# Reordered kernel prologue: dense weights loaded and reduced in quarters, context spreading shared by the scalar and vector engines, weight splitting moved earlier

A Trainium2 kernel in raw Bass, reviewed for correctness before it was run.

## The reference

~~~python
import numpy as np
import jax
import jax.numpy as jnp
def _softmax(x, axis=-1):
    return jax.nn.softmax(x, axis=axis)
def _gelu(x):
    return jax.nn.gelu(x, approximate=True)
def _silu(x):
    return jax.nn.silu(x)
def _sigmoid(x):
    return jax.nn.sigmoid(x)
def _layernorm(x, axis=-1, eps=1e-05):
    m = jnp.mean(x, axis=axis, keepdims=True)
    v = jnp.var(x, axis=axis, keepdims=True)
    return (x - m) / jnp.sqrt(v + eps)
def _scatter_add(tgt, idx, src, axis=0):
    return tgt.at[idx].add(src)
def _segment_sum(src, seg, n):
    return jax.ops.segment_sum(src, seg, n)
kernel_name = 'mk_adaln_ffn_d1_seqx_r4_39654d'
def setup_inputs(seed: int=0):
    np.random.seed(seed)
    _w = jnp.asarray
    def _rec_inputs():
        import jax
        import jax.numpy as jnp
        _rk = jax.random.key(seed)
        x = -0.000125 + 0.9999 * jax.random.normal(jax.random.fold_in(_rk, 1), (64, 64, 1024), jnp.float32)
        _lenS = 64 - jax.random.randint(jax.random.fold_in(_rk, 7), (64,), 0, max(1, 64 // 4) + 1, jnp.int32)
        _lenS2 = 64 - jax.random.randint(jax.random.fold_in(_rk, 8), (64,), 0, max(1, 64 // 4) + 1, jnp.int32)
        cond_128 = 0.0061147 + 1.02565 * jax.random.normal(jax.random.fold_in(_rk, 11), (64, 128), jnp.float32)
        fside_S_0 = -0.022604 + 0.987366 * jax.random.normal(jax.random.fold_in(_rk, 12), (64,), jnp.float32)
        return (x, cond_128, fside_S_0)
    x, cond_128, fside_S_0 = _rec_inputs()
    def _L0_cond_setup():
        import jax, jax.numpy as jnp
        import numpy as np
        from jax import lax
        N, C_IN, L = (32, 64, 1024)
        C_OUT, K, GROUPS = (64, 9, 4)
        C_DIM, PAD, STRIDE = (128, 4, 1)
        key = jax.random.key(seed)
        k1, k2, k3, k4, k5 = jax.random.split(key, 5)
        x = jax.random.normal(k1, (N, C_IN, L), dtype=jnp.float32)
        c = jax.random.normal(k2, (N, C_DIM), dtype=jnp.float32)
        weight = jax.random.normal(k3, (C_OUT, C_IN // GROUPS, K), dtype=jnp.float32)
        c_weight = jax.random.normal(k4, (C_OUT, C_DIM), dtype=jnp.float32)
        bias = jax.random.normal(k5, (C_OUT,), dtype=jnp.float32)
        return {'x': x, 'c': c, 'weight': weight, 'c_weight': c_weight, 'bias': bias}
    _L0_cond_all = _L0_cond_setup()
    _L0_cond_in = {k: v for k, v in _L0_cond_all.items() if k in ('weight', 'c_weight')}
    del _L0_cond_all
    def _L0_ffn_setup():
        import jax, jax.numpy as jnp
        import numpy as np
        def _fake_quant(x, bits, axis):
            bound = float(2 ** (bits - 1) - 1)
            absmax = jax.lax.stop_gradient(jnp.max(jnp.abs(x), axis=axis, keepdims=True))
            scale = absmax / bound
            scale = jnp.where(scale == 0.0, jnp.ones_like(scale), scale)
            s = x / scale
            clipped = jnp.clip(s, -bound, bound)
            rounded = clipped + jax.lax.stop_gradient(jnp.round(clipped) - clipped)
            return rounded * scale
        key = jax.random.key(seed)
        k1, k2, k3 = jax.random.split(key, 3)
        B, S, D, F = (4, 512, 1024, 1024)
        x = jax.random.normal(k1, (B, S, D), dtype=jnp.float32)
        kernel = jax.random.normal(k2, (D, F), dtype=jnp.float32) / np.sqrt(D)
        bias = jax.random.normal(k3, (F,), dtype=jnp.float32) * 0.01
        return {'x': x, 'kernel': kernel, 'bias': bias}
    _L0_ffn_all = _L0_ffn_setup()
    _L0_ffn_in = {k: v for k, v in _L0_ffn_all.items() if k in ('kernel', 'bias')}
    del _L0_ffn_all
    return {'x': x, 'cond_128': cond_128, 'fside_S_0': fside_S_0, 'L0_cond_weight': _L0_cond_in['weight'], 'L0_cond_c_weight': _L0_cond_in['c_weight'], 'L0_ffn_kernel': _L0_ffn_in['kernel'], 'L0_ffn_bias': _L0_ffn_in['bias']}
def reference(x, cond_128, fside_S_0, L0_cond_weight, L0_cond_c_weight, L0_ffn_kernel, L0_ffn_bias):
    import jax
    import jax.numpy as jnp
    def _L0_cond_ref(x, c, weight, c_weight, bias):
        import jax, jax.numpy as jnp
        import numpy as np
        from jax import lax
        N, C_IN, L = (32, 64, 1024)
        C_OUT, K, GROUPS = (64, 9, 4)
        C_DIM, PAD, STRIDE = (128, 4, 1)
        out = lax.conv_general_dilated(x, weight, window_strides=(STRIDE,), padding=[(PAD, PAD)], dimension_numbers=('NCH', 'OIH', 'NCH'), feature_group_count=GROUPS)
        ctx = jnp.einsum('nd,od->no', c, c_weight)
        out = out + ctx[:, :, None] + bias[None, :, None]
        return out
    def _L0_ffn_ref(x, kernel, bias):
        import jax, jax.numpy as jnp
        import numpy as np
        def _fake_quant(x, bits, axis):
            bound = float(2 ** (bits - 1) - 1)
            absmax = jax.lax.stop_gradient(jnp.max(jnp.abs(x), axis=axis, keepdims=True))
            scale = absmax / bound
            scale = jnp.where(scale == 0.0, jnp.ones_like(scale), scale)
            s = x / scale
            clipped = jnp.clip(s, -bound, bound)
            rounded = clipped + jax.lax.stop_gradient(jnp.round(clipped) - clipped)
            return rounded * scale
        xq = _fake_quant(x, bits=8, axis=-1)
        kq = _fake_quant(kernel, bits=8, axis=0)
        y = jnp.einsum('bsd,df->bsf', xq, kq)
        bq16 = _fake_quant(bias, bits=16, axis=-1)
        y = y + bq16[None, None, :]
        out = _fake_quant(y, bits=8, axis=-1)
        return out
    x = x + _L0_ffn_ref(_L0_cond_ref(x, cond_128, L0_cond_weight, L0_cond_c_weight, fside_S_0), L0_ffn_kernel, L0_ffn_bias)
    return x
_drawn_inputs = setup_inputs
def setup_inputs(seed=0):
    import zlib
    import numpy as np
    out = dict(_drawn_inputs(seed))
    spreads = {}
    factors = {'L0_ffn_bias': 52.705}
    for name, (base, spread) in spreads.items():
        noise = np.random.default_rng([zlib.crc32(name.encode()), seed]).standard_normal(out[name].shape)
        drawn = base * np.exp(spread * noise) if base else spread * noise
        out[name] = jnp.asarray(drawn.astype(out[name].dtype))
    for name, factor in factors.items():
        out[name] = (out[name] * factor).astype(out[name].dtype)
    return out
~~~

## The kernel before

This version passed the check below.

~~~python
from contextlib import ExitStack
import concourse.bass as bass
from concourse import mybir
ALU = mybir.AluOpType
ACT = mybir.ActivationFunctionType
F32 = mybir.dt.float32
F32R = mybir.dt.float32r
BF16 = mybir.dt.bfloat16
I16 = mybir.dt.int16
AX_X = mybir.AxisListType.X
P = 128
N, C, L = 64, 64, 1024
GROUPS, TAPS, C_DIM = 4, 9, 128
CG = C // GROUPS
Q = P // CG
BLOCKS = L // Q
WIN = BLOCKS + 1
PAD = TAPS // 2
TILES = N * C // P
NG = 2 * GROUPS
F = 1024
HALF = 512
PARTS = 3
CK = PARTS * TILES
TINY = 2.0 ** -126
DENSE = 4
LEVELS = DENSE + 1
SUM = DENSE + 2
STORE = SUM + 1
UNROLL = 4
RING = 4
def build(nc, xw, xr, wt, cond_t, cw_t, cond_bias, ker, bias, out):
    with ExitStack() as ctx:
        def sb(name, shape, dt):
            return ctx.enter_context(nc.sbuf_tensor(name, shape, dt))
        def ps(name, shape, dt=F32):
            return ctx.enter_context(nc.psum_tensor(name, shape, dt))
        def sem(name):
            return ctx.enter_context(nc.semaphore(name))
        ident = sb("ident", [P, P], F32)
        ident_b = sb("ident_b", [P, P], BF16)
        ones = sb("ones", [P, P], F32)
        warm = sb("warm", [P, 2], F32)
        select = sb("select", [CK, TILES], BF16)
        w_raw = sb("w_raw", [P, 2, Q, GROUPS, CG], F32)
        w_hi = sb("w_hi", [P, 2, GROUPS, Q, CG], F32R)
        w_lo = sb("w_lo", [P, 2, GROUPS, Q, CG], F32R)
        condt = sb("condt", [C_DIM, N], F32)
        cond3 = sb("cond3", [C_DIM, 2, PARTS, TILES], F32)
        cwt = sb("cwt", [C_DIM, C], F32)
        cbias = sb("cbias", [CK, C], F32)
        ctx_f = sb("ctx_f", [CK, 2, C], F32)
        ctx_rest = sb("ctx_rest", [CK, 2, 2, C], F32)
        ctx_part = sb("ctx_part", [CK, PARTS, 2, C], BF16)
        ctx3 = sb("ctx3", [CK, 2, GROUPS, Q, CG], BF16)
        k_raw = sb("k_raw", [P, Q, F], F32)
        k_max = sb("k_max", [P, F], F32)
        k_maxt = sb("k_maxt", [P, Q], F32)
        k_scale = sb("k_scale", [P, Q], F32)
        k_inv = sb("k_inv", [P, Q], F32)
        k_scale_b = sb("k_scale_b", [P, F], F32)
        k_inv_b = sb("k_inv_b", [P, F], F32)
        k_int = sb("k_int", [P, Q, F], I16)
        kq = sb("kq", [P, Q, F], BF16)
        b_row = sb("b_row", [P, F], F32)
        b_stat = sb("b_stat", [P, 4], F32)
        b_int = sb("b_int", [P, F], I16)
        bq = sb("bq", [P, F], F32)
        xwin = sb("xwin", [P, RING, NG * WIN], F32)
        x_hi = sb("x_hi", [P, 2, 2, GROUPS, WIN], F32R)
        x_lo = sb("x_lo", [P, 2, 2, GROUPS, WIN], F32R)
        col_max = sb("col_max", [P, 2, NG], F32)
        row_max = sb("row_max", [NG, 2, CG], F32)
        scale_s = sb("scale_s", [NG, 2, CG], F32)
        inv_s = sb("inv_s", [NG, 2, CG], F32)
        inv_q = sb("inv_q", [NG, 2, Q, CG], F32)
        scale_d = sb("scale_d", [NG, 2, NG, CG], F32)
        spread = sb("spread", [P, UNROLL, NG + 1], F32)
        a_int = sb("a_int", [P, 2, NG * BLOCKS], I16)
        a_lev = sb("a_lev", [P, 2, NG * BLOCKS], BF16)
        a_t = sb("a_t", [P, RING, Q, NG, CG], BF16)
        y = sb("y", [P, 2, F], F32)
        y_max = sb("y_max", [P, 2], F32)
        y_scale = sb("y_scale", [P, 2], F32)
        y_inv = sb("y_inv", [P, 2], F32)
        y_int = sb("y_int", [P, 2, F], I16)
        xrow = sb("xrow", [P, 2, F], F32)
        o_sb = sb("o_sb", [P, RING, F], F32)
        conv_ps = ps("conv_ps", [P, 2, 2, HALF])
        dense_ps = ps("dense_ps", [P, 2, HALF])
        small_ps = ps("small_ps", [P, HALF])
        turn_ps = ps("turn_ps", [P, NG, P], BF16)
        s = {name: sem(name) for name in (
            "cond_in", "w_in", "b_in", "ones_made", "ident_made", "ident_b_made", "warm_made",
            "select_made", "cond_made",
            "ctx_mm", "ctx_sum", "ctx_p1", "ctx_r1", "ctx_p2", "ctx_r2", "ctx_p3", "ctx_made",
            "w_hi_made", "w_made", "k_max_made", "k_turned", "k_maxt_made", "k_scale_made",
            "k_inv_made", "k_inv_spread", "k_inv_copied", "k_scale_spread", "k_scale_copied",
            "k_rounded", "k_divided", "k_rounded_act", "k_made", "b_max_made", "b_scale_made",
            "b_inv_made", "b_rounded", "b_made",
            "hi_made", "lo_made", "conv_made", "col_max_made", "col_turned", "row_max_made",
            "scale_made", "inv_made", "inv_repeated", "diag_made", "inv_spread", "inv_copied",
            "spread_copied", "a_rounded",
            "a_lev_made", "a_turned", "a_made", "dense_made", "scaled", "biased0", "biased1",
            "y_max_made", "y_scale_made", "y_inv_made", "y_rounded", "y_dequantised", "summed")}
        xwin_in = [sem(f"xwin_in{i}") for i in range(RING)]
        xrow_in = [sem(f"xrow_in{i}") for i in range(2)]
        k_in = [sem(f"k_in{i}") for i in range(2)]
        stored = [sem(f"stored{i}") for i in range(RING)]
        block = ctx.enter_context(nc.Block())
        def wait(eng, name, value):
            if isinstance(value, int) and value <= 0:
                return
            eng.wait_ge(s[name] if isinstance(name, str) else name, value)
        def steps(eng, step, first, last):
            lo = 2 * UNROLL
            hi = TILES - UNROLL
            for k in range(first, lo):
                step(k, k % UNROLL, k // UNROLL)
            with eng.Fori(lo // UNROLL, hi // UNROLL) as turn:
                for ph in range(UNROLL):
                    step(turn * UNROLL + ph, ph, turn)
            for k in range(hi, last):
                step(k, k % UNROLL, k // UNROLL)
        def there(t):
            return not isinstance(t, int) or 0 <= t < TILES
        def first_steps(k, n):
            return isinstance(k, int) and k == n
        def transfers(turn, ph, ahead, ring):
            return turn * (UNROLL // ring) + (ph + ahead) // ring + 1
        def half(h):
            return slice(h * HALF, (h + 1) * HALF)
        k_rows = ker.rearrange("(b q) f -> b q f", q=Q)
        @block.sync
        def _(sp):
            for ch in range(2):
                sp.dma_start(w_raw[:, ch].rearrange("p q g o -> p (q g o)"), wt[ch]
                             ).then_inc(s["w_in"], 16)
            sp.dma_start(xwin[:, 0, :], xw[0]).then_inc(xwin_in[0], 16)
            sp.dma_start(k_raw[:, :, half(0)], k_rows[:, :, half(0)]).then_inc(k_in[0], 16)
            sp.dma_start(xwin[:, 1, :], xw[1]).then_inc(xwin_in[1], 16)
            sp.dma_start(k_raw[:, :, half(1)], k_rows[:, :, half(1)]).then_inc(k_in[1], 16)
            for t in range(2, RING):
                sp.dma_start(xwin[:, t, :], xw[t]).then_inc(xwin_in[t], 16)
            sp.dma_start(b_row[:], bias.partition_broadcast(P)).then_inc(s["b_in"], 16)
            def step(k, ph, turn):
                if there(k + RING - 1) and not first_steps(k, 0):
                    wait(sp, "lo_made", k)
                    at = (ph + RING - 1) % RING
                    sp.dma_start(xwin[:, at, :], xw[k + RING - 1]).then_inc(xwin_in[at], 16)
                if there(k - SUM + 2):
                    wait(sp, "summed", k - SUM + 1)
                    sp.dma_start(xrow[:, ph % 2, :], xr[k - SUM + 2]
                                 ).then_inc(xrow_in[ph % 2], 16)
                if there(k - STORE):
                    wait(sp, "summed", k - STORE + 1)
                    at = (ph - STORE) % RING
                    sp.dma_start(out[k - STORE], o_sb[:, at, :]).then_inc(stored[at], 16)
            steps(sp, step, 0, TILES + STORE)
            for at in range(RING):
                sp.wait_ge(stored[at], 16 * (TILES // RING))
        @block.gpsimd
        def _(pool):
            pool.memset(ones[:], 1.0).then_inc(s["ones_made"], 1)
            pool.wait_ge(s["ones_made"], 1)
            pool.affine_select(out=ident[:], in_=ones[:], compare_op=ALU.is_equal, fill=0.0,
                               base=0, pattern=[[-1, P]], channel_multiplier=1
                               ).then_inc(s["ident_made"], 1)
            def k_divide(h, part):
                pool.wait_ge(s["k_inv_copied"], h + 1)
                for q in range(part * Q // 2 + 1, (part + 1) * Q // 2, 2):
                    pool.tensor_tensor(k_raw[:, q, half(h)], k_raw[:, q, half(h)],
                                       k_inv_b[:, half(h)], ALU.mult).then_inc(s["k_divided"], 1)
            def step(k, ph, turn):
                t = k - SUM
                if there(t):
                    wait(pool, "y_dequantised", t + 1)
                    wait(pool, xrow_in[ph % 2], 16 * transfers(turn, ph, -SUM, 2))
                    o = o_sb[:, (ph - SUM) % RING, :]
                    pool.tensor_tensor(o, o, xrow[:, ph % 2, :], ALU.add).then_inc(s["summed"], 1)
                t = k + 1
                if there(t):
                    wait(pool, "hi_made", t + 1)
                    wait(pool, "conv_made", t - 1)
                    pool.tensor_tensor(x_lo[:, (ph + 1) % 2].rearrange("p n g b -> p (n g b)"),
                                       xwin[:, (ph + 1) % RING, :],
                                       x_hi[:, (ph + 1) % 2].bitcast(F32)
                                       .rearrange("p n g b -> p (n g b)"), ALU.subtract
                                       ).then_inc(s["lo_made"], 1)
                if first_steps(k, 1) or first_steps(k, 2):
                    k_divide(0, k - 1)
                if first_steps(k, 3):
                    k_divide(1, 0)
                    k_divide(1, 1)
                t = k - DENSE
                if there(t):
                    wait(pool, "b_made", 1)
                    wait(pool, "scaled", 2 * t + 1)
                    pool.tensor_tensor(y[:, ph % 2, half(0)], y[:, ph % 2, half(0)],
                                       bq[:, half(0)], ALU.add).then_inc(s["biased0"], 1)
            steps(pool, step, -1, TILES + SUM)
        @block.scalar
        def _(act):
            act.dma_start(condt[:], cond_t).then_inc(s["cond_in"], 16)
            act.dma_start(cwt[:], cw_t).then_inc(s["cond_in"], 16)
            act.dma_start(cbias[:], cond_bias.partition_broadcast(CK)).then_inc(s["cond_in"], 16)
            act.wait_ge(s["ones_made"], 1)
            act.activation(warm[:], ones[:, 0:2], ACT.Copy, scale=ones[:, 2:3]
                           ).then_inc(s["warm_made"], 1)
            act.wait_ge(s["w_in"], 32)
            for ch in range(2):
                act.copy(w_hi[:, ch], w_raw[:, ch].rearrange("p q g o -> p g q o")
                         ).then_inc(s["w_hi_made"], 1)
            def k_inv_copy(h):
                act.wait_ge(s["k_inv_spread"], h + 1)
                act.copy(k_inv_b[:, half(h)], dense_ps[:, h, :]).then_inc(s["k_inv_copied"], 1)
            def k_scale_copy(h):
                act.wait_ge(s["k_scale_spread"], h + 1)
                act.copy(k_scale_b[:, half(h)], dense_ps[:, h, :]
                         ).then_inc(s["k_scale_copied"], 1)
            def k_cast_odd(h, part):
                for i in range(part * Q // 4, (part + 1) * Q // 4):
                    q = 2 * i + 1
                    act.wait_ge(s["k_divided"], h * Q // 2 + i + 1)
                    act.copy(k_int[:, q, half(h)], k_raw[:, q, half(h)]
                             ).then_inc(s["k_rounded_act"], 1)
                    act.wait_ge(s["k_rounded_act"], h * Q // 2 + i + 1)
                    act.copy(kq[:, q, half(h)], k_int[:, q, half(h)]
                             ).then_inc(s["k_made"], 1)
            def k_cast_even(h):
                for i in range(Q // 2):
                    act.wait_ge(s["k_rounded"], h * Q // 2 + i + 1)
                    act.copy(kq[:, 2 * i, half(h)], k_int[:, 2 * i, half(h)]
                             ).then_inc(s["k_made"], 1)
            def bias_levels():
                act.wait_ge(s["b_inv_made"], 1)
                act.activation(b_int[:], b_row[:], ACT.Copy, scale=b_stat[:, 2:3]
                               ).then_inc(s["b_rounded"], 1)
                act.wait_ge(s["b_rounded"], 1)
                act.activation(bq[:], b_int[:], ACT.Copy, scale=b_stat[:, 1:2]
                               ).then_inc(s["b_made"], 1)
            def split_hi(k, ph, turn):
                t = k + 1
                if there(t):
                    wait(act, xwin_in[(ph + 1) % RING], 16 * transfers(turn, ph, 1, RING))
                    wait(act, "conv_made", t - 1)
                    wait(act, "lo_made", t - 1)
                    act.copy(x_hi[:, (ph + 1) % 2].rearrange("p n g b -> p (n g b)"),
                             xwin[:, (ph + 1) % RING, :]).then_inc(s["hi_made"], 1)
            def cast_levels(k, ph):
                t, at = k - 2, ph % 2
                if there(t):
                    wait(act, "a_rounded", t + 1)
                    wait(act, "a_turned", t - 1)
                    act.copy(a_lev[:, at], a_int[:, at]).then_inc(s["a_lev_made"], 1)
            def step(k, ph, turn):
                if isinstance(k, int) and k < DENSE:
                    split_hi(k, ph, turn)
                    cast_levels(k, ph)
                else:
                    cast_levels(k, ph)
                    split_hi(k, ph, turn)
                if first_steps(k, 1) or first_steps(k, 3):
                    k_inv_copy(k // 2)
                t = k - 2
                if there(t):
                    wait(act, "a_turned", t + 1)
                    wait(act, "dense_made", 2 * (t - RING) + 2)
                    act.copy(a_t[:, (ph - 2) % RING].rearrange("b q j o -> b j q o"),
                             turn_ps[:].rearrange("b j (q o) -> b j q o", q=Q)
                             ).then_inc(s["a_made"], 1)
                t, at = k - LEVELS, (ph - LEVELS) % 2
                if there(t):
                    wait(act, "y_dequantised", t - 1)
                    wait(act, "y_inv_made", t + 1)
                    act.activation(y_int[:, at], y[:, at, :], ACT.Copy, scale=y_inv[:, at:at + 1]
                                   ).then_inc(s["y_rounded"], 1)
                    o_at = (ph - LEVELS) % RING
                    wait(act, stored[o_at], 16 * (transfers(turn, ph, -LEVELS, RING) - 1))
                    wait(act, "y_rounded", t + 1)
                    act.activation(o_sb[:, o_at, :], y_int[:, at], ACT.Copy,
                                   scale=y_scale[:, at:at + 1]).then_inc(s["y_dequantised"], 1)
                if first_steps(k, 2):
                    k_scale_copy(0)
                    k_cast_odd(0, 0)
                if first_steps(k, 3):
                    k_cast_odd(0, 1)
                    k_cast_even(0)
                    k_cast_even(1)
                    k_cast_odd(1, 0)
                if first_steps(k, 4):
                    k_scale_copy(1)
                    k_cast_odd(1, 1)
                    bias_levels()
            steps(act, step, -1, TILES + LEVELS)
        @block.tensor
        def _(pe):
            pe.wait_ge(s["cond_made"], 1)
            for ns in range(2):
                mm = pe.matmul(small_ps[0:CK, ns * C:(ns + 1) * C],
                               cond3[:, ns].rearrange("d p t -> d (p t)"), cwt[:],
                               start=True, stop=True)
            mm.then_inc(s["ctx_mm"], 1)
            def conv(t, at, g):
                bank, i = g // 2, g % 2
                if g == 0:
                    wait(pe, "lo_made", t + 1)
                    wait(pe, "a_rounded", t - 1)
                if i == 0:
                    for c in range(4):
                        pe.matmul(conv_ps[:, at, bank, c * BLOCKS:(c + 1) * BLOCKS],
                                  ctx3[:, c % 2, g + c // 2].rearrange("k q o -> k (q o)"),
                                  select[:, bass.ds(t, 1)].to_broadcast([CK, BLOCKS]),
                                  start=(c == 0), stop=False, skip_group_check=True)
                for ch in range(2):
                    for x, w in ((x_lo, w_hi), (x_hi, w_lo), (x_hi, w_hi)):
                        mm = pe.matmul(
                            conv_ps[:, at, bank, 2 * i * BLOCKS:2 * (i + 1) * BLOCKS]
                            .rearrange("p (n b) -> p n b", n=2),
                            w[:, ch, g].rearrange("p q o -> p (q o)"),
                            x[:, at, :, g, ch:ch + BLOCKS],
                            start=False, stop=False, skip_group_check=True)
                if g == GROUPS - 1:
                    mm.then_inc(s["conv_made"], 1)
            def turn_max(t, at):
                wait(pe, "col_max_made", t + 1)
                wait(pe, "spread_copied", t)
                pe.transpose(small_ps[0:NG, 0:P], col_max[:, at], ident[:]
                             ).then_inc(s["col_turned"], 1)
            def spread_scales(t, at):
                wait(pe, "inv_repeated", t + 1)
                pe.matmul(small_ps[:, P:P + NG], inv_q[:, at].rearrange("j q o -> j (q o)"),
                          ident[0:NG, 0:NG], start=True, stop=True)
                pe.transpose(small_ps[:, P + NG:P + 2 * NG],
                             scale_d[:, at].rearrange("j i o -> j (i o)"), ident[0:NG, 0:NG]
                             ).then_inc(s["inv_spread"], 1)
            def turn_levels(t, at):
                wait(pe, "a_lev_made", t + 1)
                wait(pe, "a_made", t)
                for j in range(NG):
                    mm = pe.transpose(turn_ps[:, j, :], a_lev[:, at, j * BLOCKS:(j + 1) * BLOCKS],
                                      ident_b[:])
                mm.then_inc(s["a_turned"], 1)
            def dense(t, at, h):
                if h == 0:
                    wait(pe, "a_made", t + 1)
                wait(pe, "scaled", 2 * t - 1 + h)
                for q in range(Q):
                    mm = pe.matmul(dense_ps[:, h, :], a_t[:, at, q].rearrange("b j o -> b (j o)"),
                                   kq[:, q, half(h)], start=(q == 0), stop=(q == Q - 1))
                mm.then_inc(s["dense_made"], 1)
            tiles_of_half = HALF // P
            def k_turn(h):
                pe.wait_ge(s["k_max_made"], h + 1)
                for j in range(tiles_of_half):
                    mm = pe.transpose(dense_ps[:, h, j * P:(j + 1) * P],
                                      k_max[:, h * HALF + j * P:h * HALF + (j + 1) * P], ident[:])
                mm.then_inc(s["k_turned"], 1)
            def k_spread(h, src, done):
                for j in range(tiles_of_half):
                    f = h * tiles_of_half + j
                    mm = pe.matmul(dense_ps[:, h, j * P:(j + 1) * P],
                                   src[:, f:f + 1].to_broadcast([P, P]), ident[:],
                                   start=True, stop=True)
                mm.then_inc(s[done], 1)
            def k_spread_inv(h):
                pe.wait_ge(s["k_inv_made"], h + 1)
                k_spread(h, k_inv, "k_inv_spread")
            def k_spread_scale(h):
                pe.wait_ge(s["k_inv_copied"], h + 1)
                k_spread(h, k_scale, "k_scale_spread")
            pe.wait_ge(s["ident_b_made"], 1)
            pe.wait_ge(s["w_made"], 1)
            pe.wait_ge(s["ctx_made"], 1)
            def step(k, ph, turn):
                at, before = ph % 2, (ph - 1) % 2
                if there(k):
                    conv(k, at, 0)
                if there(k - 1):
                    turn_max(k - 1, before)
                if there(k):
                    conv(k, at, 1)
                if first_steps(k, 1) or first_steps(k, 3):
                    k_spread_inv(k // 2)
                if first_steps(k, 2) or first_steps(k, 4):
                    k_spread_scale(k // 2 - 1)
                if first_steps(k, 2):
                    k_turn(1)
                if there(k - 2):
                    turn_levels(k - 2, at)
                if there(k):
                    conv(k, at, 2)
                    conv(k, at, 3)
                if first_steps(k, 0):
                    k_turn(0)
                if there(k - 1):
                    spread_scales(k - 1, before)
                if first_steps(k, DENSE):
                    pe.wait_ge(s["k_made"], Q)
                if there(k - DENSE):
                    dense(k - DENSE, (ph - DENSE) % RING, 0)
                    if first_steps(k, DENSE):
                        pe.wait_ge(s["k_made"], 2 * Q)
                    dense(k - DENSE, (ph - DENSE) % RING, 1)
            steps(pe, step, 0, TILES + DENSE)
        @block.vector
        def _(dve):
            dve.wait_ge(s["ident_made"], 1)
            dve.tensor_copy(ident_b[:], ident[:]).then_inc(s["ident_b_made"], 1)
            for part in range(PARTS):
                rows = slice(part * TILES, (part + 1) * TILES)
                dve.tensor_copy(select[rows, :], ident[rows, rows]).then_inc(s["select_made"], 1)
            dve.wait_ge(s["cond_in"], 48)
            dve.tensor_copy(cond3[:], condt[:].rearrange("d (t n) -> d n t", n=2).unsqueeze(2)
                            .to_broadcast([C_DIM, 2, PARTS, TILES])).then_inc(s["cond_made"], 1)
            dve.wait_ge(s["ctx_mm"], 1)
            dve.tensor_tensor(ctx_f[:], small_ps[0:CK, 0:2 * C].rearrange("k (n c) -> k n c", n=2),
                              cbias[:].unsqueeze(1).to_broadcast([CK, 2, C]), ALU.add
                              ).then_inc(s["ctx_sum"], 1)
            dve.wait_ge(s["ctx_sum"], 1)
            dve.tensor_copy(ctx_part[:, 0], ctx_f[:]).then_inc(s["ctx_p1"], 1)
            dve.wait_ge(s["ctx_p1"], 1)
            dve.tensor_tensor(ctx_rest[:, 0], ctx_f[:], ctx_part[:, 0], ALU.subtract
                              ).then_inc(s["ctx_r1"], 1)
            dve.wait_ge(s["ctx_r1"], 1)
            dve.tensor_copy(ctx_part[:, 1], ctx_rest[:, 0]).then_inc(s["ctx_p2"], 1)
            dve.wait_ge(s["ctx_p2"], 1)
            dve.tensor_tensor(ctx_rest[:, 1], ctx_rest[:, 0], ctx_part[:, 1], ALU.subtract
                              ).then_inc(s["ctx_r2"], 1)
            dve.wait_ge(s["ctx_r2"], 1)
            dve.tensor_copy(ctx_part[:, 2], ctx_rest[:, 1]).then_inc(s["ctx_p3"], 1)
            dve.wait_ge(s["ctx_p3"], 1)
            dve.wait_ge(s["select_made"], PARTS)
            for part in range(PARTS):
                rows = slice(part * TILES, (part + 1) * TILES)
                for ns in range(2):
                    ins = dve.tensor_copy(
                        ctx3[rows, ns], ctx_part[rows, part, ns]
                        .rearrange("k (g o) -> k g o", g=GROUPS).unsqueeze(2)
                        .to_broadcast([TILES, GROUPS, Q, CG]))
            ins.then_inc(s["ctx_made"], 1)
            dve.wait_ge(s["w_hi_made"], 2)
            for ch in range(2):
                ins = dve.tensor_tensor(w_lo[:, ch], w_raw[:, ch].rearrange("p q g o -> p g q o"),
                                        w_hi[:, ch].bitcast(F32), ALU.subtract)
            ins.then_inc(s["w_made"], 1)
            tiles_of_half = HALF // P
            def k_maxima(h):
                dve.wait_ge(k_in[h], 16)
                dve.tensor_reduce(k_max[:, half(h)],
                                  k_raw[:, :, half(h)].rearrange("p q f -> p f q"), AX_X, ALU.max,
                                  apply_absolute_value=True).then_inc(s["k_max_made"], 1)
            def k_scales(h):
                cols = slice(h * tiles_of_half, (h + 1) * tiles_of_half)
                dve.wait_ge(s["k_turned"], h + 1)
                dve.tensor_reduce(k_maxt[:, cols],
                                  dense_ps[:, h, :].rearrange("p (j b) -> p j b", b=P),
                                  AX_X, ALU.max).then_inc(s["k_maxt_made"], 1)
                dve.wait_ge(s["k_maxt_made"], h + 1)
                dve.tensor_scalar(k_scale[:, cols], k_maxt[:, cols], 1.0 / 127, TINY, ALU.mult,
                                  ALU.max).then_inc(s["k_scale_made"], 1)
                dve.wait_ge(s["k_scale_made"], h + 1)
                dve.reciprocal(k_inv[:, cols], k_scale[:, cols]).then_inc(s["k_inv_made"], 1)
            def k_round(h):
                dve.wait_ge(s["k_inv_copied"], h + 1)
                for i in range(Q // 2):
                    dve.tensor_tensor(k_int[:, 2 * i, half(h)], k_raw[:, 2 * i, half(h)],
                                      k_inv_b[:, half(h)], ALU.mult
                                      ).then_inc(s["k_rounded"], 1)
            def bias_scale():
                dve.wait_ge(s["b_in"], 16)
                dve.tensor_reduce(b_stat[:, 0:1], b_row[:], AX_X, ALU.max,
                                  apply_absolute_value=True).then_inc(s["b_max_made"], 1)
                dve.wait_ge(s["b_max_made"], 1)
                dve.tensor_scalar(b_stat[:, 1:2], b_stat[:, 0:1], 1.0 / 32767, TINY, ALU.mult,
                                  ALU.max).then_inc(s["b_scale_made"], 1)
                dve.wait_ge(s["b_scale_made"], 1)
                dve.reciprocal(b_stat[:, 2:3], b_stat[:, 1:2]).then_inc(s["b_inv_made"], 1)
            def scale_half(t, at, ring_at, h):
                wait(dve, "dense_made", 2 * t + h + 1)
                wait(dve, "y_rounded", t - 1)
                if first_steps(t, 0):
                    dve.wait_ge(s["k_scale_copied"], 2)
                dve.scalar_tensor_tensor(out=y[:, at, half(h)], in0=dense_ps[:, h, :],
                                         scalar=spread[:, ring_at, NG:NG + 1],
                                         in1=k_scale_b[:, half(h)],
                                         op0=ALU.mult, op1=ALU.mult).then_inc(s["scaled"], 1)
            def step(k, ph, turn):
                t, at = k - 1, (ph - 1) % 2
                late, late_at = k - LEVELS, (ph - LEVELS) % 2
                m = slice(late_at, late_at + 1)
                if there(t):
                    wait(dve, "conv_made", t + 1)
                    wait(dve, "col_turned", t - 1)
                    dve.tensor_reduce(col_max[:, at],
                                      conv_ps[:, at].rearrange("p n (j b) -> p (n j) b", b=BLOCKS),
                                      AX_X, ALU.max, apply_absolute_value=True
                                      ).then_inc(s["col_max_made"], 1)
                if there(late):
                    scale_half(late, late_at, (ph - LEVELS) % UNROLL, 1)
                if there(t):
                    wait(dve, "col_turned", t + 1)
                    dve.tensor_reduce(row_max[:, at],
                                      small_ps[0:NG, 0:P].rearrange("j (q o) -> j o q", q=Q),
                                      AX_X, ALU.max).then_inc(s["row_max_made"], 1)
                if there(late):
                    wait(dve, "scaled", 2 * late + 2)
                    if first_steps(late, 0):
                        dve.wait_ge(s["b_made"], 1)
                    dve.tensor_tensor(y[:, late_at, half(1)], y[:, late_at, half(1)],
                                      bq[:, half(1)], ALU.add).then_inc(s["biased1"], 1)
                if there(t):
                    wait(dve, "row_max_made", t + 1)
                    wait(dve, "diag_made", t - 1)
                    dve.tensor_scalar(scale_s[:, at], row_max[:, at], 1.0 / 127, TINY, ALU.mult,
                                      ALU.max).then_inc(s["scale_made"], 1)
                if there(t):
                    wait(dve, "scale_made", t + 1)
                    dve.reciprocal(inv_s[:, at], scale_s[:, at]).then_inc(s["inv_made"], 1)
                    wait(dve, "inv_spread", t - 1)
                    dve.tensor_tensor(scale_d[:, at],
                                      scale_s[:, at].unsqueeze(1).to_broadcast([NG, NG, CG]),
                                      ident[0:NG, 0:NG].unsqueeze(2).to_broadcast([NG, NG, CG]),
                                      ALU.mult).then_inc(s["diag_made"], 1)
                    wait(dve, "inv_made", t + 1)
                    dve.tensor_copy(inv_q[:, at], inv_s[:, at].unsqueeze(1)
                                    .to_broadcast([NG, Q, CG])).then_inc(s["inv_repeated"], 1)
                if first_steps(k, 0):
                    k_maxima(0)
                    k_scales(0)
                if first_steps(k, 1):
                    k_maxima(1)
                if first_steps(k, 2):
                    k_scales(1)
                    k_round(0)
                if first_steps(k, 3):
                    k_round(1)
                    bias_scale()
                if there(late):
                    wait(dve, "biased0", late + 1)
                    wait(dve, "biased1", late + 1)
                    dve.tensor_reduce(y_max[:, m], y[:, late_at, :], AX_X, ALU.max,
                                      apply_absolute_value=True).then_inc(s["y_max_made"], 1)
                if there(t):
                    wait(dve, "inv_spread", t + 1)
                    dve.tensor_copy(spread[:, (ph - 1) % UNROLL, 0:NG], small_ps[:, P:P + NG]
                                    ).then_inc(s["inv_copied"], 1)
                    dve.tensor_reduce(spread[:, (ph - 1) % UNROLL, NG:NG + 1],
                                      small_ps[:, P + NG:P + 2 * NG], AX_X, ALU.max
                                      ).then_inc(s["spread_copied"], 1)
                if there(late):
                    wait(dve, "y_max_made", late + 1)
                    wait(dve, "y_dequantised", late - 1)
                    dve.tensor_scalar(y_scale[:, m], y_max[:, m], 1.0 / 127, TINY, ALU.mult,
                                      ALU.max).then_inc(s["y_scale_made"], 1)
                if there(t):
                    wait(dve, "inv_copied", t + 1)
                    wait(dve, "a_lev_made", t - 1)
                    dve.tensor_tensor(a_int[:, at].rearrange("p (j b) -> p j b", b=BLOCKS),
                                      conv_ps[:, at].rearrange("p n (j b) -> p (n j) b", b=BLOCKS),
                                      spread[:, (ph - 1) % UNROLL, 0:NG].unsqueeze(2)
                                      .to_broadcast([P, NG, BLOCKS]), ALU.mult
                                      ).then_inc(s["a_rounded"], 1)
                if there(late):
                    wait(dve, "y_scale_made", late + 1)
                    dve.reciprocal(y_inv[:, m], y_scale[:, m]).then_inc(s["y_inv_made"], 1)
                if there(k - DENSE):
                    scale_half(k - DENSE, (ph - DENSE) % 2, (ph - DENSE) % UNROLL, 0)
            steps(dve, step, 0, TILES + LEVELS)
def kernel(x, cond_128, fside_S_0, L0_cond_weight, L0_cond_c_weight, L0_ffn_kernel, L0_ffn_bias):
    import numpy as np
    import concourse.bacc as bacc
    from concourse.bass_utils import run_bass_kernel_spmd
    x = np.asarray(x).reshape(TILES, 2, GROUPS, CG, L)
    padded = np.pad(x, ((0, 0),) * 4 + ((PAD, PAD),))
    windows = padded.reshape(TILES, 2, GROUPS, CG, WIN, Q)[..., ::-1].transpose(0, 5, 3, 1, 2, 4)
    taps = np.asarray(L0_cond_weight).reshape(GROUPS, CG, CG, TAPS)[..., ::-1].transpose(2, 3, 0, 1)
    taps = np.pad(taps.reshape(CG, TAPS, C), ((0, 0), (Q - 1, Q - 1), (0, 0)))
    toeplitz = np.stack([np.stack([taps[:, Q * (1 - ch) + u:Q * (1 - ch) + u + Q]
                                   for u in range(Q)]) for ch in range(2)])
    arrays = {
        "x_windows": windows.reshape(TILES, P, NG * WIN),
        "x_rows": x.transpose(0, 2, 1, 3, 4).reshape(TILES, P, L),
        "taps": toeplitz.reshape(2, P, Q * C),
        "cond_t": np.asarray(cond_128).T,
        "c_weight_t": np.asarray(L0_cond_c_weight).T,
        "cond_bias": np.asarray(fside_S_0),
        "ffn_kernel": np.asarray(L0_ffn_kernel),
        "ffn_bias": np.asarray(L0_ffn_bias),
    }
    arrays = {k: np.ascontiguousarray(v) for k, v in arrays.items()}
    nc = bacc.Bacc("TRN2", target_bir_lowering=False, num_devices=1)
    args = [nc.dram_tensor(k, v.shape, mybir.dt.from_np(v.dtype), kind="ExternalInput").ap()
            for k, v in arrays.items()]
    out = nc.dram_tensor("out", (TILES, P, F), F32, kind="ExternalOutput").ap()
    build(nc, *args, out)
    got = run_bass_kernel_spmd(nc, [arrays], core_ids=[0]).results[0]["out"]
    return np.ascontiguousarray(got.reshape(TILES, GROUPS, 2, CG, F).transpose(0, 2, 1, 3, 4)
                                ).reshape(N, C, F)
~~~

## The change

The change shortens the start-up of the fused convolution and quantised dense kernel. The dense matrix arrives in four column quarters, so that its maxima can start sooner and interleave with the first activation windows. The copies that spread the three bf16 parts of the context move partly to the scalar engine. The vector engine splits the convolution weights while it would otherwise wait for the conditioning inputs and the context product. In the early tiles, the second transposition of the maxima and its scale step move behind work that is ready earlier.

~~~diff
--- before.py
+++ after.py
@@ -104,9 +104,9 @@
             "a_lev_made", "a_turned", "a_made", "dense_made", "scaled", "biased0", "biased1",
             "y_max_made", "y_scale_made", "y_inv_made", "y_rounded", "y_dequantised", "summed")}
         xwin_in = [sem(f"xwin_in{i}") for i in range(RING)]
         xrow_in = [sem(f"xrow_in{i}") for i in range(2)]
-        k_in = [sem(f"k_in{i}") for i in range(2)]
+        k_in = [sem(f"k_in{i}") for i in range(4)]
         stored = [sem(f"stored{i}") for i in range(RING)]
         block = ctx.enter_context(nc.Block())
         def wait(eng, name, value):
             if isinstance(value, int) and value <= 0:
@@ -129,19 +129,27 @@
         def transfers(turn, ph, ahead, ring):
             return turn * (UNROLL // ring) + (ph + ahead) // ring + 1
         def half(h):
             return slice(h * HALF, (h + 1) * HALF)
+        def quarter(qr):
+            return slice(qr * HALF // 2, (qr + 1) * HALF // 2)
         k_rows = ker.rearrange("(b q) f -> b q f", q=Q)
+        def spread_context(copy, part):
+            rows = slice(part * TILES, (part + 1) * TILES)
+            for ns in range(2):
+                copy(ctx3[rows, ns], ctx_part[rows, part, ns]
+                     .rearrange("k (g o) -> k g o", g=GROUPS).unsqueeze(2)
+                     .to_broadcast([TILES, GROUPS, Q, CG])).then_inc(s["ctx_made"], 1)
         @block.sync
         def _(sp):
             for ch in range(2):
                 sp.dma_start(w_raw[:, ch].rearrange("p q g o -> p (q g o)"), wt[ch]
                              ).then_inc(s["w_in"], 16)
             sp.dma_start(xwin[:, 0, :], xw[0]).then_inc(xwin_in[0], 16)
-            sp.dma_start(k_raw[:, :, half(0)], k_rows[:, :, half(0)]).then_inc(k_in[0], 16)
-            sp.dma_start(xwin[:, 1, :], xw[1]).then_inc(xwin_in[1], 16)
-            sp.dma_start(k_raw[:, :, half(1)], k_rows[:, :, half(1)]).then_inc(k_in[1], 16)
-            for t in range(2, RING):
+            for t, quarters in ((1, (0,)), (2, (1, 2)), (3, (3,))):
+                for qr in quarters:
+                    sp.dma_start(k_raw[:, :, quarter(qr)], k_rows[:, :, quarter(qr)]
+                                 ).then_inc(k_in[qr], 16)
                 sp.dma_start(xwin[:, t, :], xw[t]).then_inc(xwin_in[t], 16)
             sp.dma_start(b_row[:], bias.partition_broadcast(P)).then_inc(s["b_in"], 16)
             def step(k, ph, turn):
                 if there(k + RING - 1) and not first_steps(k, 0):
@@ -291,9 +299,13 @@
                 if first_steps(k, 4):
                     k_scale_copy(1)
                     k_cast_odd(1, 1)
                     bias_levels()
-            steps(act, step, -1, TILES + LEVELS)
+            step(-1, -1 % UNROLL, -1)
+            for part in range(PARTS - 1):
+                act.wait_ge(s[f"ctx_p{part + 1}"], 1)
+                spread_context(act.copy, part)
+            steps(act, step, 0, TILES + LEVELS)
         @block.tensor
         def _(pe):
             pe.wait_ge(s["cond_made"], 1)
             for ns in range(2):
@@ -350,9 +362,9 @@
                                    kq[:, q, half(h)], start=(q == 0), stop=(q == Q - 1))
                 mm.then_inc(s["dense_made"], 1)
             tiles_of_half = HALF // P
             def k_turn(h):
-                pe.wait_ge(s["k_max_made"], h + 1)
+                pe.wait_ge(s["k_max_made"], 2 * (h + 1))
                 for j in range(tiles_of_half):
                     mm = pe.transpose(dense_ps[:, h, j * P:(j + 1) * P],
                                       k_max[:, h * HALF + j * P:h * HALF + (j + 1) * P], ident[:])
                 mm.then_inc(s["k_turned"], 1)
@@ -369,10 +381,11 @@
             def k_spread_scale(h):
                 pe.wait_ge(s["k_inv_copied"], h + 1)
                 k_spread(h, k_scale, "k_scale_spread")
             pe.wait_ge(s["ident_b_made"], 1)
-            pe.wait_ge(s["w_made"], 1)
-            pe.wait_ge(s["ctx_made"], 1)
+            pe.wait_ge(s["w_made"], 2)
+            pe.wait_ge(s["select_made"], PARTS)
+            pe.wait_ge(s["ctx_made"], 2 * PARTS)
             def step(k, ph, turn):
                 at, before = ph % 2, (ph - 1) % 2
                 if there(k):
                     conv(k, at, 0)
@@ -383,17 +396,17 @@
                 if first_steps(k, 1) or first_steps(k, 3):
                     k_spread_inv(k // 2)
                 if first_steps(k, 2) or first_steps(k, 4):
                     k_spread_scale(k // 2 - 1)
-                if first_steps(k, 2):
-                    k_turn(1)
                 if there(k - 2):
                     turn_levels(k - 2, at)
                 if there(k):
                     conv(k, at, 2)
                     conv(k, at, 3)
                 if first_steps(k, 0):
                     k_turn(0)
+                if first_steps(k, 2):
+                    k_turn(1)
                 if there(k - 1):
                     spread_scales(k - 1, before)
                 if first_steps(k, DENSE):
                     pe.wait_ge(s["k_made"], Q)
@@ -409,11 +422,18 @@
             dve.tensor_copy(ident_b[:], ident[:]).then_inc(s["ident_b_made"], 1)
             for part in range(PARTS):
                 rows = slice(part * TILES, (part + 1) * TILES)
                 dve.tensor_copy(select[rows, :], ident[rows, rows]).then_inc(s["select_made"], 1)
+            def split_weights(ch):
+                dve.wait_ge(s["w_hi_made"], ch + 1)
+                dve.tensor_tensor(w_lo[:, ch], w_raw[:, ch].rearrange("p q g o -> p g q o"),
+                                  w_hi[:, ch].bitcast(F32), ALU.subtract
+                                  ).then_inc(s["w_made"], 1)
+            split_weights(0)
             dve.wait_ge(s["cond_in"], 48)
             dve.tensor_copy(cond3[:], condt[:].rearrange("d (t n) -> d n t", n=2).unsqueeze(2)
                             .to_broadcast([C_DIM, 2, PARTS, TILES])).then_inc(s["cond_made"], 1)
+            split_weights(1)
             dve.wait_ge(s["ctx_mm"], 1)
             dve.tensor_tensor(ctx_f[:], small_ps[0:CK, 0:2 * C].rearrange("k (n c) -> k n c", n=2),
                               cbias[:].unsqueeze(1).to_broadcast([CK, 2, C]), ALU.add
                               ).then_inc(s["ctx_sum"], 1)
@@ -429,27 +449,14 @@
                               ).then_inc(s["ctx_r2"], 1)
             dve.wait_ge(s["ctx_r2"], 1)
             dve.tensor_copy(ctx_part[:, 2], ctx_rest[:, 1]).then_inc(s["ctx_p3"], 1)
             dve.wait_ge(s["ctx_p3"], 1)
-            dve.wait_ge(s["select_made"], PARTS)
-            for part in range(PARTS):
-                rows = slice(part * TILES, (part + 1) * TILES)
-                for ns in range(2):
-                    ins = dve.tensor_copy(
-                        ctx3[rows, ns], ctx_part[rows, part, ns]
-                        .rearrange("k (g o) -> k g o", g=GROUPS).unsqueeze(2)
-                        .to_broadcast([TILES, GROUPS, Q, CG]))
-            ins.then_inc(s["ctx_made"], 1)
-            dve.wait_ge(s["w_hi_made"], 2)
-            for ch in range(2):
-                ins = dve.tensor_tensor(w_lo[:, ch], w_raw[:, ch].rearrange("p q g o -> p g q o"),
-                                        w_hi[:, ch].bitcast(F32), ALU.subtract)
-            ins.then_inc(s["w_made"], 1)
+            spread_context(dve.tensor_copy, PARTS - 1)
             tiles_of_half = HALF // P
-            def k_maxima(h):
-                dve.wait_ge(k_in[h], 16)
-                dve.tensor_reduce(k_max[:, half(h)],
-                                  k_raw[:, :, half(h)].rearrange("p q f -> p f q"), AX_X, ALU.max,
+            def k_maxima(qr):
+                dve.wait_ge(k_in[qr], 16)
+                dve.tensor_reduce(k_max[:, quarter(qr)],
+                                  k_raw[:, :, quarter(qr)].rearrange("p q f -> p f q"), AX_X, ALU.max,
                                   apply_absolute_value=True).then_inc(s["k_max_made"], 1)
             def k_scales(h):
                 cols = slice(h * tiles_of_half, (h + 1) * tiles_of_half)
                 dve.wait_ge(s["k_turned"], h + 1)
@@ -526,14 +533,16 @@
                     dve.tensor_copy(inv_q[:, at], inv_s[:, at].unsqueeze(1)
                                     .to_broadcast([NG, Q, CG])).then_inc(s["inv_repeated"], 1)
                 if first_steps(k, 0):
                     k_maxima(0)
+                    k_maxima(1)
                     k_scales(0)
                 if first_steps(k, 1):
-                    k_maxima(1)
+                    k_maxima(2)
                 if first_steps(k, 2):
+                    k_maxima(3)
+                    k_round(0)
                     k_scales(1)
-                    k_round(0)
                 if first_steps(k, 3):
                     k_round(1)
                     bias_scale()
                 if there(late):
~~~

## The check

The check is the build for the chip, then a run in the instruction-level simulator with its race detector on. The run must end, and the outputs must be finite and agree with the reference within bounds. The ways it can end:

A. it passes
B. a data race: two accesses to the same memory (SBUF, PSUM or DRAM) that nothing orders, a PSUM bank conflict among them
C. a semaphore race: a wait that different increments can meet, or an increment or clear that is not ordered with a wait and can change what the wait sees
D. deadlock or hang: instructions wait on each other for ever, whether the build finds the cycle, the simulator stops, or the run times out
E. NaN or inf turns up in an output or on the way
F. wrong values: finite, but they differ from the reference by more than the check allows
G. a read of memory that was never written or still holds another tile's data, or an access out of bounds
H. the build refuses the kernel: no space, an operand or instruction that the hardware rules do not allow, or a check of the builder such as low-precision accumulation
I. the chip stops the program with an error

## The review, before the run

Only the prologue and steps 0 to 2 change. The steady loop's counts and ring arithmetic are untouched.

**Least trusted: `ctx_made`, now raised by two engines.**
- ACT spreads parts 0 and 1, two copies each, for 4 increments. DVE spreads part 2, for 2.
- PE waits for `2 * PARTS` = 6, the full total, so no subset of increments can satisfy it.
- The writers cover `ctx3` rows 0–31, 32–63 and 64–95, which are disjoint.
- ACT reads part 0 after `ctx_p1` and part 1 after `ctx_p2`. DVE reads part 2 after `ctx_p3`. DVE's concurrent writes go to other `PARTS` columns.
- The wait for 6 includes DVE's increments, which follow `ctx_sum`. So DVE has finished reading `small_ps` before PE's `turn_max` overwrites it.

**Removed waits.**
- DVE's wait on `select_made` used to reach PE through `ctx_made`. PE now has its own `pe.wait_ge(s["select_made"], PARTS)`.
- `w_made` rises once per channel and PE waits for 2.
- `split_weights(ch)` waits for `w_hi_made >= ch + 1`. ACT raises that only after `w_in` reaches 32, so `w_raw` is also ordered.

**ACT prologue.**
- `step(-1, -1 % UNROLL, -1)` gives phase 3, turn -1, as `steps` did.
- Its window wait is 16 × (-1 + 1 + 1) = 16. The main sequence then starts at 0, so no step is skipped or repeated.

**Deadlock in the prologue.**
- `split_weights(0)` now precedes `cond_made`, but ACT's `w_hi` copies depend only on `ones_made` and `w_in`.
- ACT waits for `ctx_p1` and `ctx_p2`. These need PE's `ctx_mm` and earlier DVE work, not ACT step 0. There is no cycle.

**Deadlock in steps 0–3.**
- DVE step 0 makes `k_max_made` 2, which `k_turn(0)` awaits after `conv(0, 3)`.
- DVE step 1 makes it 3. DVE step 2 makes it 4, after `col_turned` 2 from PE's `turn_max(1)`, which PE issues before `k_turn(1)`.
- PE reaches `k_turn(1)` through `turn_levels(0)`. That needs `a_lev_made` 1, hence `a_rounded` 1 from DVE step 1, and ACT's `split_hi` for tile 3. That copy needs `conv_made` 2 and `lo_made` 2. None needs DVE to finish step 2.
- `k_round(0)` needs `k_inv_copied` 1 from ACT step 1, fed by PE step 1. `k_scales(1)` then gets `k_turned` 2.
- PE's following `spread_scales(1)` needs `inv_repeated` 2, which DVE makes before `k_maxima(3)`.
- In step 3, `k_spread_inv(1)`, `k_inv_copy(1)`, `k_divide(1, …)` and `k_round(1)` follow that chain without a cycle.

**`k_raw` and `k_max`.**
- `quarter(qr)` covers 256 columns, and the four quarters cover 1024 exactly. Each DMA has its own semaphore with a wait for 16.
- Pool's in-place `k_divide(h, …)` follows `k_inv_copied`, which depends on both quarter maxima of that half. No unread quarter is scaled early, and the other half's DMAs and reductions touch other columns.
- `k_turn(h)` waits for `2 * (h + 1)`, and DVE raises the count in quarter order.

**PSUM.**
- `k_turn(1)` is still the first use of `dense_ps` bank 1. PE rewrites that bank only after `k_inv_made` 2, hence after DVE's read, and again only after `k_inv_copied` 2.
- Bank 0's chain is unchanged. Moving the transposes past `conv(2, 2)` and `conv(2, 3)` disturbs no accumulation group, because those use other banks.

**Operands and numerics.**
- The ACT copies have three free dimensions, like the existing `w_hi` copy, plus a zero-step broadcast. Start partitions are 0 and 32.
- A bf16-to-bf16 copy is exact. The maxima over quarters equal the maxima over halves. `k_made` still totals 16 in the same order.
- Two extra semaphores bring the named total to 78, under the 256 on the core, of which some are reserved.

Chances: A 91%, B 3%, C 2%, D 2%, E 0.3%, F 0.5%, G 0.4%, H 0.7%, I 0.1%.

Forecast: A

## The result

The version passed the check.

## Which parts matter

Each of these was run through the same check:

- the change without its part at lines 140 to 295 (from `sp.dma_start(k_raw[:, :, half(0)], k_rows[:, :, half(0)]).then_inc(k_i`) of the kernel before: deadlocked ("DeadlockException: Deadlock detected! / simulate(): machine quiescent with 17 timeline(s) still parked — deadlock: /   core 0 I-2043: parked on SemWait { wait: SyncWait { sync_type: semaphore, id: 120, ant_name: Some("k_turned"), wait_mode: sem_ge_imm, wait_value: Some(1), wait_reg: None }, receive_overhead_ns: 7 }")
- the change without its part at lines 354 to 374 (from `pe.wait_ge(s["k_max_made"], h + 1)`) of the kernel before: failed with a semaphore race ("SemaphoreRace: DVE (I-2043) increments semaphore 116:ctx_made from 3 to 4 and is not ordered after PE (I-830)'s wait for it >= 1, which can be met by Activation (I-459) (incremented it to 1) and also by this update: on hardware the wait may pass after either.")
- the change without its part at lines 433 to 535 (from `dve.wait_ge(s["select_made"], PARTS)`) of the kernel before: failed with a data race ("RaceCondition: Single-core race (core 0) / WRITE(ctx3) without proper synchronization with prior op WRITE(ctx3) which is Activation instruction #8, but this WRITE is only synchronized with Activation instructions through #6. / Prior Instruction I-459 : ACT TensorCopy wait:S[ctx_p1]>=1 out=[dt.bfloat16@ctx3_set:[[1024, 32], [1, 512]]] in=[dt.bfloat16@ctx_part_set:[[384, 32], [16, 4], [0, 8], [1, 16]]]  update:S[ctx_made]++1")

## Why

The riskiest place is the shared filling of `ctx3`. In the new code ACT copies parts 0 and 1, and DVE copies part 2 with `spread_context(dve.tensor_copy, PARTS - 1)`. Each part has two copies, and each copy raises `ctx_made` by one. ACT gives 4, DVE gives 2, and PE waits with `pe.wait_ge(s["ctx_made"], 2 * PARTS)`, which is 6. Only the complete set meets that wait, so the order between the engines does not matter.

**The count.** The run without the change at the PE waits kept a wait for 1. It failed on "DVE (I-2043) increments semaphore 116:ctx_made from 3 to 4". At most three of ACT's four increments can have come before that one, so a DVE increment landed before ACT's last. Nothing in the code orders ACT's copies against DVE's, so any total below 6 could be met by different sets of increments. That part also restores `k_max_made` to `h + 1` and `w_made` to 1, and drops PE's `select_made` wait. The run stopped at `ctx_made`, so it does not judge those three.

**The share of rows.** `rows = slice(part * TILES, (part + 1) * TILES)` keeps the two writers on separate partitions. The run that put the old DVE block back had DVE write all three parts while ACT still wrote two. It ended in a race on `ctx3`, with ACT's part 0 copy (`wait:S[ctx_p1]>=1`) as the prior write. ACT's reads are ordered by `act.wait_ge(s[f"ctx_p{part + 1}"], 1)`. DVE's later writes to `ctx_part` go to other parts.

**The producers.** The run without the new DMA order and ACT copies deadlocked on `k_turned` at 1.
- DVE raises `ctx_made` to 2 in its prologue. In step 0 it then reaches `dve.wait_ge(s["k_turned"], h + 1)` in `k_scales(0)`.
- PE raises `k_turned` at the end of `k_turn(0)`. That lies in its step 0, after the wait for 6 that stands before `steps`.

So DVE waits for PE, and PE waits for four increments that no engine will give. The message prints only the `k_turned` waiter; PE's place is read from the code. In that run the two half loads would leave `k_in[2]` and `k_in[3]` at zero, a second hang that was not reached.

**The quarters.** `k_turn(h)` reads 512 columns of `k_max`, which are two quarters, and waits for `2 * (h + 1)`. DVE makes quarters 0 and 1 in step 0, quarter 2 in step 1 and quarter 3 in step 2. With `h + 1`, `k_turn(0)` could start after quarter 0 alone. That slip alone was not run. Pool scales a half in place only after `k_inv_copied`, which follows both maxima of that half.

**The moved transpose.** `k_turn(1)` now follows `conv(k, at, 3)` in step 2, and DVE runs `k_round(0)` before `k_scales(1)`. `k_round(0)` needs `k_inv_copied` 1, which comes from step 1 of PE and ACT, so it does not wait for `k_turn(1)`. PE's next wait, in `spread_scales(1)`, needs `inv_repeated` 2, which DVE raises before `k_maxima(3)`. The moves of `k_turn(1)` and of `split_weights` were not run alone. The pass shows that they do no harm under this check, not whether the rest needs them.

**ACT's start.** `step(-1, -1 % UNROLL, -1)` gives phase 3 and turn -1, as `steps` did, and the loop then begins at 0.

## On a chip

The pass does not show that the prologue became faster, and no time is printed. The Trainium skill's SBUF page says that ACT never waits for another engine's SBUF ports, while a DVE instruction with two SBUF inputs, such as `split_weights`, contends with Pool instructions that read SBUF. How much that costs here rests on nothing shown.

## The review in hindsight

The forecast was right, and the step that decided it was the count under "Least trusted". It says that ACT gives 4 increments and DVE gives 2, and that PE waits for "the full total, so no subset of increments can satisfy it". Together with the disjoint rows, this is what two of the part-out runs tested: one failed on a smaller count, the other on overlapping writes. The third hung in a way that the same count explains.

There is one loose line. The phrase "three free dimensions, like the existing `w_hi` copy, plus a zero-step broadcast" reads as four. The race message prints three free dimensions for the source, `[16, 4], [0, 8], [1, 16]`, and the zero-step one is among them. The destination is a single run of 512. Nothing in the verdict depended on it.

## What to carry to other kernels

When work that one engine signalled is split over two, check that the consumer waits for the full total of both, because where nothing orders the two engines a smaller count can be met by different increments. Where the work repeats and nothing orders the two engines, check also that neither engine can raise the count for the next round before that wait is met. Add up the increments per engine and compare them with the wait: too small a wait gave a semaphore race here, and a missing share is the code's explanation of the hang. Check too that the old producer gave up the regions it handed over, since both writing them was a data race.
